# A change to a kernel

A Trainium2 kernel in raw Bass. Each change is traced through the code before it is run; then its result is given, and at the end why.

## The inputs

From the reference program:

~~~python
kernel_name = 'mk_gnn_ffn_d1_gnn_r8_d13a0a'
~~~

The reference program's inputs, by name, type and shape:

~~~text
x: float32 [6250, 256]
src: int32 [206250]
dst: int32 [206250]
edge_type_8: int32 [206250]
node_type_5: int32 [6250]
L0_gnn_basis0: float32 [4, 256, 256]
L0_gnn_comp0: float32 [8, 4]
L0_gnn_root0: float32 [256, 256]
L0_gnn_bias0: float32 [256]
L0_gnn_basis1: float32 [4, 256, 256]
L0_gnn_comp1: float32 [8, 4]
L0_gnn_root1: float32 [256, 256]
L0_gnn_bias1: float32 [256]
L0_gnn_lin_w: float32 [5, 256, 256]
L0_gnn_lin_b: float32 [5, 256]
L0_ffn_gamma: float32 [256]
L0_ffn_beta: float32 [256]
L0_ffn_Wr: float32 [256, 8]
L0_ffn_br: float32 [8]
L0_ffn_W1: float32 [8, 256, 512]
L0_ffn_b1: float32 [8, 512]
L0_ffn_W2: float32 [8, 512, 256]
L0_ffn_b2: float32 [8, 256]
~~~

## The kernel

This version passes the check below. Parts that the changes do not touch are left out, as marked.

~~~python
from contextlib import ExitStack
import math
import concourse.bass as bass
from concourse import mybir
ALU = mybir.AluOpType
ACT = mybir.ActivationFunctionType
AX = mybir.AxisListType
F32 = mybir.dt.float32
BF16 = mybir.dt.bfloat16
I32 = mybir.dt.int32
U32 = mybir.dt.uint32
P = 128
N, D, E, R, NBASIS, TYPES = 6250, 256, 206250, 8, 4, 5
EXPERTS, HID = 8, 512
EPS = 1e-5
HALVES = D // P
HCH = HID // P
BD = 64
SLOTS = BD * R
BLOCKS = -(-N // BD)
PAIRS = -(-N // P)
NPAD = PAIRS * P
LAST = N - (PAIRS - 1) * P
MEAN = E / N
START = 1
RUN = 3
TILES = 18
CAP = TILES * P
EROWS, ECOLS = 125, E // 125
EWINDOWS = E // CAP + 2
PADLEN, PADROWS = EWINDOWS * CAP - E, 6
PADKEY = float(BLOCKS * SLOTS)
GROUP = 7
GROUPS = PAIRS // GROUP
PARTS = 3
MROWS = BLOCKS * SLOTS + 2 * P
MCOLS = D + 1
def tile_windows():
    out = []
    for k in range(TILES):
        a, b = P * k / MEAN, (P * k + P - 1) / MEAN
        spread = 4.5 * math.sqrt(MEAN - 1) / MEAN
        out.append((max(0, math.floor(a - spread * math.sqrt(a) - 0.5)),
                    min(BD, math.ceil(b + spread * math.sqrt(b) + 0.5) + 1)))
    return out
WIN = tile_windows()
HOT_AT = [R * sum(hi - lo for lo, hi in WIN[:k]) for k in range(TILES + 1)]
HOT_MAX = R * max(hi - lo for lo, hi in WIN)
class Chain:
    def __init__(self, eng, sem):
        self.eng, self.sem, self.base, self.n = eng, sem, 0, 0
    def begin(self, base):
        self.base, self.n = base, 0
    def link(self, ins):
        self.n += 1
        ins.then_inc(self.sem, 1)
        self.eng.wait_ge(self.sem, self.base + self.n)
def build(nc, x, src, dst, etype, ntype, basis0, comp0, root0, bias0, basis1, comp1, root1, bias1,
          lin_w, lin_b, gamma, beta, Wr, br, W1, b1, W2, b2, out):
    with ExitStack() as ctx:
        def sb(name, shape, dt):
            return ctx.enter_context(nc.sbuf_tensor(name, shape, dt))
        def sem(name):
            return ctx.enter_context(nc.semaphore(name))
        def dram(name, shape, dt):
            return nc.dram_tensor(name, shape, dt, kind="Internal").ap()
        key_d = dram("key_d", (EWINDOWS * CAP,), F32)
        src_d = dram("src_d", (EWINDOWS * CAP,), F32)
        table = [dram("table0", (NPAD, PARTS * D), BF16), dram("table1", (NPAD, PARTS * D), BF16)]
        idx_d = dram("idx_d", (P, BLOCKS, TILES), I32)
        rel_d = dram("rel_d", (P, BLOCKS, TILES), F32)
        inv_d = dram("inv_d", (BLOCKS, SLOTS), F32)
        featT = sb("featT", [P, HALVES, NPAD], F32)
        slot = sb("slot", [P, TILES, PARTS * D], BF16)
        wrel = sb("wrel", [P, R, HALVES, D], F32)
        scaled = sb("scaled", [P, HALVES, R, P], F32)
        basis = scaled[:, :, :, :].rearrange("p a r n -> p (a r n)").rearrange(
            "p (b k e) -> p b k e", b=NBASIS, k=HALVES)
        ffn_w = sb("ffn_w", [P, HALVES * EXPERTS * HID + EXPERTS * HCH * D], F32)
        w1_sb = ffn_w[:, 0:HALVES * EXPERTS * HID].rearrange("p (e k h) -> p e k h", e=EXPERTS, k=HALVES)
        w2_sb = ffn_w[:, HALVES * EXPERTS * HID:].rearrange("p (e c d) -> p e c d", e=EXPERTS, c=HCH)
        linw_sb = sb("linw_sb", [P, TYPES, HALVES, D], F32)
        root_sb = sb("root_sb", [P, HALVES, D], F32)
        wr_sb = sb("wr_sb", [P, HALVES, EXPERTS], F32)
# ... lines 85 to 92 left out
        ident = sb("ident", [P, P], F32)
        ones_b = sb("ones_b", [P, P], BF16)
        ones_f = sb("ones_f", [P, P], F32)
# ... lines 96 to 115 left out
        idle = sb("idle", [P, 1], F32)
# ... lines 117 to 126 left out
        o = sb("o", [P, D], F32)
        def carve(t, at, n):
            return t[:, at:at + n]
        GW = GROUP * D
        xg = [carve(ffn_w, i * GW, GW).rearrange("p (t d) -> p t d", t=GROUP) for i in range(2)]
# ... lines 132 to 141 left out
        early = slot[:, :, :].rearrange("p t d -> p (t d)").bitcast(F32)
# ... lines 143 to 149 left out
        rel_all = hot[:, :, :].rearrange("p a c -> p (a c)").bitcast(F32)[:, 0:BLOCKS * TILES].rearrange(
            "p (b t) -> p b t", t=TILES)
        padt = [inv[0:PADROWS, :, :].rearrange("p a c -> p (a c)")[:, 0:PADLEN // PADROWS],
                act[0:PADROWS, :, :, :].rearrange("p a c n -> p (a c n)")[:, 0:PADLEN // PADROWS]]
        limit_col = sb("limit_col", [P, 1], F32)
        limit_row = x1[:, 0:BLOCKS]
        before = x1[:, P:P + BLOCKS]
        found = sb("found", [P, 4], F32)
        row_i = sb("row_i", [P, 1], I32)
        start_i = sb("start_i", [P, 1], I32)
        bank = [ctx.enter_context(nc.psum_tensor(f"bank{i}", [P, 512], F32)) for i in range(8)]
        S = bank[0:2]
        T, T2, C = bank[2], bank[3], bank[4]
        HP = bank[4:6]
        YP = bank[6:8]
        raw_in = [sem(f"raw_in{i}") for i in range(3)]
        s_const = sem("s_const")
        weights_in = sem("weights_in")
        basis_in = [sem(f"basis_in{i}") for i in range(2)]
        ffn_in = sem("ffn_in")
# ... lines 170 to 172 left out
        s_count = sem("s_count")
        row_ready = sem("row_ready")
        rows_in = sem("rows_in")
        start_ready = sem("start_ready")
        win_in = sem("win_in")
        win_rel = sem("win_rel")
        win_T = sem("win_T")
        win_copied = sem("win_copied")
        tables_ready = sem("tables_ready")
        tables_out = sem("tables_out")
        pool_waited = sem("pool_waited")
        s_dve = sem("s_dve")
        s_wrel = sem("s_wrel")
        xg_in = [sem(f"xg_in{i}") for i in range(2)]
        g_stat = sem("g_stat")
        g_norm = sem("g_norm")
        g_var = sem("g_var")
        g_std = sem("g_std")
        ln_var = sem("ln_var")
        ln_std = sem("ln_std")
        margin_done = sem("margin_done")
# ... lines 194 to 200 left out
        g_out = [sem(f"g_out{i}") for i in range(2)]
        idx_in = [sem(f"idx_in{i}") for i in range(2)]
        gathered = [sem(f"gathered{k}") for k in range(TILES)]
        used = {k: sem(f"used{k}") for k in range(RUN - 1, TILES, RUN)}
        hot_ready = sem("hot_ready")
        sc_ready = sem("sc_ready")
# ... lines 207 to 214 left out
        parts_out = sem("parts_out")
# ... lines 216 to 228 left out
        wfT_done = sem("wfT_done")
        h_ps = sem("h_ps")
        h_act = sem("h_act")
        y_ps = sem("y_ps")
        y_acc = sem("y_acc")
        b2_ps = sem("b2_ps")
        o_done = sem("o_done")
        out_done = sem("out_done")
        N_WEIGHTS = 12
        def summed(eng, G, h, back=0):
            eng.wait_ge(used[TILES - 1], G * 2 + (START + h + 1 - back))
        block = ctx.enter_context(nc.Block())
        x_g = x[0:(GROUPS - 1) * GROUP * P, :].rearrange("(g t p) d -> g p t d", t=GROUP, p=P)
        tab_g = table[0].rearrange("(g t p) d -> g p t d", t=GROUP, p=P)
        tab_p = table[1].rearrange("(g p) d -> g p d", p=P)
        inv_p = inv_d.rearrange("(g a) s -> g a s", a=2)
        @block.sync
        def _(sp):
            for q in (relu_done, rest_done, o_done, mid_done, lo_done, znT_done, lin_acc, *used.values()):
                sp.sem_inc(q, START)
            for i, a in enumerate((dst, etype, src)):
                sp.dma_start(raw[:, i, :], a.rearrange("(p c) -> p c", p=EROWS)).then_inc(raw_in[i], 16)
            def load_group(i, g):
                if not isinstance(g, int) or g >= 2:
                    sp.wait_ge(g_norm, g - 1)
                if isinstance(g, int) and g == GROUPS - 1:
                    base = g * GROUP * P
                    sp.dma_start(xg[i][:, 0:GROUP - 1, :], x[base:base + (GROUP - 1) * P, :].rearrange(
                        "(t p) d -> p t d", p=P)).then_inc(xg_in[i], 16)
                    sp.dma_start(xg[i][0:LAST, GROUP - 1, :], x[N - LAST:N, :]).then_inc(xg_in[i], 16)
                else:
                    src_ap = x_g[g] if isinstance(g, int) else x_g[bass.ds(g, 1), :, :, :].rearrange(
                        "a p t d -> (a p) t d")
                    sp.dma_start(xg[i], src_ap).then_inc(xg_in[i], 16)
            load_group(0, 0)
            load_group(1, 1)
# ... lines 265 to 284 left out
            def store_group(i, g):
                sp.wait_ge(g_hi, g + 1)
                sp.wait_ge(g_mid, g + 1)
                sp.wait_ge(g_lo, g + 1)
                dst_ap = tab_g[g] if isinstance(g, int) else tab_g[bass.ds(g, 1), :, :, :].rearrange(
                    "a p t d -> (a p) t d")
                sp.dma_start(dst_ap, gparts[i].rearrange("p t q d -> p t (q d)")).then_inc(g_out[i], 16)
            with sp.Fori(0, (GROUPS - 1) // 2 - 1) as g2:
                for i in range(2):
                    store_group(i, g2 * 2 + i)
                    load_group(i, g2 * 2 + i + 2)
            store_group(0, GROUPS - 3)
            load_group(0, GROUPS - 1)
            store_group(1, GROUPS - 2)
            store_group(0, GROUPS - 1)
            sp.wait_ge(tables_ready, 1)
            sp.dma_start(idx_d, idx_all[:, :, :]).then_inc(tables_out, 16)
            sp.dma_start(rel_d, rel_all).then_inc(tables_out, 16)
            sp.wait_ge(tables_out, 32)
            def load_edges(h, G, p):
                summed(sp, G, h, back=2)
                b = p * 2 + h
                cut = bass.ds(b, 1)
                sp.dma_start(idx[:, h, :], idx_d[:, cut, :].rearrange("p a t -> p (a t)")).then_inc(idx_in[h], 16)
                sp.dma_start(rel[:, h, :], rel_d[:, cut, :].rearrange("p a t -> p (a t)")).then_inc(idx_in[h], 16)
            def store_inv(p):
                sp.wait_ge(sc_ready, p * 2 + 2)
                sp.dma_start(inv_p[bass.ds(p, 1), :, :], inv[0:1, :, :]).then_inc(inv_out, 16)
            for h in range(2):
                load_edges(h, 0, 0)
            with sp.Fori(1, PAIRS) as p:
                for h in range(2):
                    load_edges(h, p, p)
                store_inv(p - 1)
            store_inv(PAIRS - 1)
            for i in range(2):
                sp.wait_ge(g_out[i], 16 * (4 - i))
            sp.wait_ge(g_Tc, GROUPS)
            sp.dma_start(w1_sb.rearrange("p e k h -> p (e k) h"),
# ... lines 324 to 332 left out
            def load_inv(h, G, p):
                sp.wait_ge(sc_ready, (G * 2 + h) - 1)
                sp.dma_start(inv[:, h, :], inv_p[bass.ds(p, 1), h, :].rearrange(
                    "a s -> (a s)").partition_broadcast(P)).then_inc(inv_in[h], 16)
            def load_nodes(p, n=P):
                sp.wait_ge(lin_acc, START + 6 * p)
                at = bass.ds(p * P, n)
                sp.dma_start(xcur[0:n, :], x[at, :]).then_inc(node_in, 16)
                sp.dma_start(ntcol[0:n, :], ntype[at].rearrange("(p a) -> p a", a=1)).then_inc(node_in, 16)
                sp.dma_start(ntrow[:, 0:n], ntype[at].partition_broadcast(TYPES)).then_inc(node_in, 16)
            for h in range(2):
                load_edges(h, PAIRS, 0)
                load_inv(h, PAIRS, 0)
            with sp.Fori(1, PAIRS) as p:
                for h in range(2):
                    load_edges(h, p + PAIRS, p)
                    load_inv(h, p + PAIRS, p)
                load_nodes(p - 1)
            load_nodes(PAIRS - 1, LAST)
            sp.wait_ge(out_done, 16 * PAIRS)
        @block.gpsimd
        def _(gp):
            def plain():
                gp.sem_inc(pool_waited, 1)
            gp.memset(padt[0], PADKEY)
            gp.memset(padt[1], 0.0).then_inc(s_const, 1)
# ... lines 359 to 369 left out
            gp.iota(pid[:, :], [[0, 1]], base=0, channel_multiplier=1, allow_small_or_imprecise_dtypes=True)
            gp.memset(ident[:, :], 0.0).then_inc(s_const, 1)
            gp.wait_ge(s_const, 2)
            gp.affine_select(out=ident[:, :], in_=ident[:, :], compare_op=ALU.not_equal, fill=1.0, base=0,
                             pattern=[[-1, P]], channel_multiplier=1).then_inc(s_const, 1)
            gp.wait_ge(row_ready, 1)
            gp.wait_ge(edges_out, 64)
            gp.indirect_dma_start(out=rows, out_offset=None, in_=key_d[0:E].rearrange("(p c) -> p c", c=ECOLS),
                                  in_offset=bass.IndirectOffsetOnAxis(ap=row_i[0:BLOCKS, 0:1], axis=0)).then_inc(rows_in, 16)
            gp.wait_ge(start_ready, 1)
            for i, a in enumerate((key_d, src_d)):
                gp.indirect_dma_start(out=win[:, i, :], out_offset=None,
                                      in_=a.rearrange("(p c) -> p c", c=CAP),
                                      in_offset=bass.IndirectOffsetOnAxis(ap=start_i[0:BLOCKS, 0:1], axis=1)).then_inc(win_in, 16)
            def mid(i, g):
                gp.wait_ge(g_rest, g + 1)
                gp.wait_ge(g_out[i], 16 * ((g - i) // 2) if isinstance(g, int) else 8 * (g - i))
                gp.tensor_copy(gparts[i][:, :, 1, :], grest).then_inc(g_mid, 1)
            mid(0, 0)
            mid(1, 1)
            with gp.Fori(1, (GROUPS - 1) // 2) as g2:
                for i in range(2):
                    gp.wait_ge(g_rest, g2 * 2 + i + 1)
                    gp.wait_ge(g_out[i], g2 * 16)
                    plain()
                    gp.tensor_copy(gparts[i][:, :, 1, :], grest).then_inc(g_mid, 1)
            mid(0, GROUPS - 1)
            def gathers(layer, G):
                blocks = [gp.snap(G * 2 + (START + h)) for h in range(2)]
                for h in range(2):
                    n = blocks[h]
                    gp.wait_ge(idx_in[h], G * 32 + 32)
                    for k in range(TILES):
                        if k % RUN == 0:
                            gp.wait_ge(used[k + RUN - 1], n)
                            plain()
                        gp.indirect_dma_start(out=slot[:, k, :], out_offset=None, in_=table[layer],
                                              in_offset=bass.IndirectOffsetOnAxis(ap=idx[:, h, k:k + 1], axis=0)).then_inc(gathered[k], 16)
            for i in range(2):
                gp.wait_ge(g_out[i], 16 * (4 - i))
            with gp.Fori(0, PAIRS) as p:
                gathers(0, p)
            gp.wait_ge(parts_out, 16 * PAIRS)
            with gp.Fori(PAIRS, 2 * PAIRS) as p:
                gathers(1, p)
        @block.scalar
        def _(act_):
            sc = nc.scalar
            def norm_group(i, g):
                act_.wait_ge(g_var, g + 1)
                sc.activation(gvar[:, :], gvar[:, :], ACT.Sqrt, bias=eps_col[:, :]).then_inc(g_std, 1)
                act_.wait_ge(g_stat, g + 1)
                if not isinstance(g, int) or g >= 2:
                    act_.wait_ge(g_Tc, g - 1)
# ... lines 424 to 429 left out
                if not isinstance(g, int) or g >= 2:
                    act_.wait_ge(g_out[i], 8 * (g - i))
                sc.activation(gparts[i][:, :, 0, :], xn[i], ACT.Copy).then_inc(g_hi, 1)
                for j in range(4):
# ... lines 434 to 446 left out
            act_.wait_ge(weights_in, 16 * N_WEIGHTS)
            def relu(layer, G, p):
                act_.wait_ge(tr_done, G + 1)
                if layer == 0:
                    act_.wait_ge(hT_done, p)
                    act_.wait_ge(feat_saved, p)
                for k in range(HALVES):
                    last = sc.activation(hcur[:, k, :], T[:, k * P:(k + 1) * P], ACT.Relu,
                                         bias=bias_sb[layer][:, k:k + 1])
                last.then_inc(relu_done, 1)
            def publish(p):
                act_.wait_ge(hT_done, p + 1)
                act_.wait_ge(parts_out, p * 16)
                sc.activation(parts[:, 0, :], T2[:, 0:D], ACT.Copy).then_inc(hi_done, 1)
                act_.wait_ge(rest_done, START + p + 1)
                sc.activation(parts[:, 1, :], rest[:, :], ACT.Copy).then_inc(mid_done, 1)
                act_.wait_ge(lo_done, START + p + 1)
                act_.wait_ge(mid_done, START + p + 1)
                act_.dma_start(tab_p[bass.ds(p, 1), :, :].rearrange("a p d -> (a p) d"),
                               parts[:, :, :].rearrange("p q d -> p (q d)")).then_inc(parts_out, 16)
            relu(0, 0, 0)
            publish(0)
# ... lines 469 to 471 left out
            def dense(p, n=P):
# ... lines 473 to 484 left out
                for e in range(EXPERTS):
# ... lines 486 to 492 left out
                    if e == 4:
                        act_.wait_ge(wfT_ps, p + 1)
                        sc.activation(wfT[:, :], T2[0:EXPERTS, 256:256 + P], ACT.Copy).then_inc(wfT_done, 1)
                act_.wait_ge(o_done, START + p + 1)
                act_.dma_start(out[bass.ds(p * P, n), :], o[0:n, :]).then_inc(out_done, 16)
            dense(0)
            with act_.Fori(1, PAIRS - 1) as p:
                dense(p)
            dense(PAIRS - 1, LAST)
            act_.wait_ge(out_done, 16 * PAIRS)
        @block.vector
        def _(dve):
            v = nc.vector
            ch = Chain(dve, s_dve)
            def plain():
                v.memset(idle[:, :], 0.0)
            dve.wait_ge(s_const, 3)
            for i in range(3):
                dve.wait_ge(raw_in[i], 16)
            v.scalar_tensor_tensor(out=edge_f[:, 0, :], in0=raw[:, 0, :], scalar=float(R), in1=raw[:, 1, :],
                                   op0=ALU.mult, op1=ALU.add).then_inc(edges_f, 1)
            v.tensor_copy(edge_f[:, 1, :], raw[:, 2, :]).then_inc(edges_f, 1)
            dve.wait_ge(edges_f, 2)
            v.tensor_scalar(before[0:EROWS, :], limit_row[0:EROWS, :], edge_f[:, 0, 0:1], None,
                            ALU.is_gt).then_inc(s_before, 1)
            dve.wait_ge(s_count, 1)
            B = slice(0, BLOCKS)
            ch.link(v.tensor_scalar(found[B, 0:1], T[B, 0:1], -1.0, 0.0, ALU.add, ALU.max))
            v.tensor_copy(row_i[B, :], found[B, 0:1]).then_inc(row_ready, 1)
            dve.wait_ge(rows_in, 16)
            ch.link(v.tensor_scalar(rows, rows, limit_col[B, 0:1], None, ALU.is_lt))
            ch.link(v.tensor_reduce(found[B, 1:2], rows, AX.X, ALU.add))
            ch.link(v.scalar_tensor_tensor(out=found[B, 2:3], in0=found[B, 0:1], scalar=float(ECOLS),
                                           in1=found[B, 1:2], op0=ALU.mult, op1=ALU.add))
            v.tensor_copy(start_i[B, :], found[B, 2:3]).then_inc(start_ready, 1)
            def group(i, g):
                dve.wait_ge(xg_in[i], 8 * (g - i) + 16 + (16 if isinstance(g, int) and g == GROUPS - 1 else 0))
# ... lines 530 to 541 left out
                v.scalar_tensor_tensor(out=gshift[:, i, :], in0=gmv[:, :, 0], scalar=-1.0,
                                       in1=grstd[:, i, :], op0=ALU.mult, op1=ALU.mult).then_inc(g_stat, 1)
                dve.wait_ge(g_hi, g + 1)
                dve.wait_ge(g_mid, g)
                dve.wait_ge(g_lo, g)
                v.tensor_tensor(grest, xn[i], gparts[i][:, :, 0, :], ALU.subtract).then_inc(g_rest, 1)
                dve.wait_ge(g_mid, g + 1)
                v.tensor_tensor(gparts[i][:, :, 2, :], grest, gparts[i][:, :, 1, :],
                                ALU.subtract).then_inc(g_lo, 1)
            GL = 3
            ch0 = ch.n
# ... lines 553 to 562 left out
            v.tensor_scalar(win[:, 0, :], win[:, 0, :], limit_col[B, 0:1], None,
                            ALU.subtract).then_inc(win_rel, 1)
            for j in range(TILES // 2):
                dve.wait_ge(win_T, j + 1)
                for a in range(2):
                    k = 2 * j + a
                    pb = bank[4 + j % 2][:, a * 256:a * 256 + BLOCKS]
                    pi = bank[4 + j % 2][:, a * 256 + P:a * 256 + P + BLOCKS]
                    v.tensor_scalar(rel_all[:, :, k], pb, float(-R * WIN[k][0]), None, ALU.add)
                    last = v.tensor_copy(idx_all[:, :, k], pi)
                last.then_inc(win_copied, 1)
            dve.wait_ge(win_copied, TILES // 2)
            v.memset(found[:, 3:4], 0.0).then_inc(tables_ready, 1)
            def relations(layer):
                dve.wait_ge(basis_in[layer], 16 * (layer + 1))
                for b in range(NBASIS):
                    for r in range(R):
                        s = comp_sb[layer][:, r * NBASIS + b:r * NBASIS + b + 1]
                        if b == 0:
                            last = v.tensor_scalar(wrel[:, r, :, :], basis[:, b, :, :], s, None, ALU.mult)
                        else:
                            last = v.scalar_tensor_tensor(out=wrel[:, r, :, :], in0=basis[:, b, :, :], scalar=s,
                                                          in1=wrel[:, r, :, :], op0=ALU.mult, op1=ALU.add)
                    ch.link(last) if b < NBASIS - 1 else last.then_inc(s_wrel, 1)
            def one_hots(h, G):
                dve.wait_ge(idx_in[h], G * 32 + 32)
                summed(dve, G, h, back=2)
                for k in range(TILES):
                    w = HOT_AT[k + 1] - HOT_AT[k]
                    last = v.tensor_scalar(hot[:, h, HOT_AT[k]:HOT_AT[k + 1]], iota_b[:, 0:w],
                                           rel[:, h, k:k + 1], None, ALU.is_equal)
                last.then_inc(hot_ready, 1)
            def scale(layer, h, G, p):
                summed(dve, G, h)
                iv = inv[:, h, :]
# ... lines 598 to 604 left out
                for k in range(HALVES):
                    last = v.tensor_tensor(
                        scaled[:, k, :, h * BD:(h + 1) * BD].rearrange("p r n -> p n r"),
                        S[k][:, :].rearrange("p (n r) -> p n r", r=R),
                        iv.rearrange("p (n r) -> p n r", r=R), ALU.mult)
                last.then_inc(sc_ready, 1)
            def save(p):
                dve.wait_ge(relu_done, START + p + 1)
                v.tensor_copy(featT[:, :, bass.ds(p * P, P)], hcur[:, :, :]).then_inc(feat_saved, 1)
                dve.wait_ge(hi_done, p + 1)
                dve.wait_ge(mid_done, START + p)
                dve.wait_ge(lo_done, START + p)
                v.tensor_tensor(rest[:, :], T2[:, 0:D], parts[:, 0, :], ALU.subtract).then_inc(rest_done, 1)
                dve.wait_ge(mid_done, START + p + 1)
                v.tensor_tensor(parts[:, 2, :], rest[:, :], parts[:, 1, :], ALU.subtract).then_inc(lo_done, 1)
            def layer_norm(dst_, src_, count):
                plain()
                ch.link(v.bn_stats(stats[:, :], src_))
                plain()
                v.bn_aggr(mv[:, :], stats[:, :]).then_inc(ln_var, 1)
                dve.wait_ge(ln_std, count)
                ch.link(v.reciprocal(rstd[:, :], std[:, :]))
                return v.tensor_scalar(dst_, src_, mv[:, 0:1], rstd[:, 0:1], ALU.subtract, ALU.mult)
            def typed(p):
                dve.wait_ge(node_in, p * 48 + 48)
                v.tensor_scalar(tmask[:, :], iota8[:, 0:TYPES], ntcol[:, 0:1], None, ALU.is_equal)
                v.tensor_scalar(tmaskT[:, :], ntrow[:, :], pid[0:TYPES, 0:1], None,
                                ALU.is_equal).then_inc(mask_done, 1)
                dve.wait_ge(mask_done, p + 1)
                dve.wait_ge(o_done, START + p)
                for j in range(TYPES + 1):
# ... lines 636 to 638 left out
                    v.scalar_tensor_tensor(out=x1[:, :], in0=YP[j % 2][:, 0:D], scalar=s, in1=acc[:, :],
                                           op0=ALU.mult, op1=ALU.add).then_inc(lin_acc, 1)
                    dve.wait_ge(lin_acc, START + p * 6 + j + 1)
                dve.wait_ge(znT_done, START + p)
                ch.link(layer_norm(zn[:, :], x1[:, :], p * 2 + 1))
                layer_norm(zn[:, :], zn[:, :], p * 2 + 2).then_inc(zn_done, 1)
            def route(p):
# ... lines 646 to 652 left out
                v.tensor_copy(topf[:, :], topi[:, 0:2])
                v.tensor_tensor(soft[:, 0:1], top[:, 0:1], top[:, 1:2], ALU.subtract).then_inc(margin_done, 1)
                dve.wait_ge(tanh_done, p + 1)
                v.tensor_scalar(soft[:, 2:3], soft[:, 1:2], 0.5, 0.5, ALU.mult, ALU.add)
                ch.link(v.tensor_scalar(soft[:, 3:4], soft[:, 1:2], -0.5, 0.5, ALU.mult, ALU.add))
                v.tensor_scalar(wfull[:, 0, :], iota8[:, :], topf[:, 0:1], soft[:, 2:3], ALU.is_equal, ALU.mult)
                ch.link(v.tensor_scalar(wfull[:, 1, :], iota8[:, :], topf[:, 1:2], soft[:, 3:4],
                                        ALU.is_equal, ALU.mult))
                v.tensor_tensor(wfull[:, 0, :], wfull[:, 0, :], wfull[:, 1, :], ALU.add).then_inc(wf_done, 1)
                dve.wait_ge(wf_done, p + 1)
            def mix(p):
                for e in range(EXPERTS):
                    dve.wait_ge(y_ps, p * EXPERTS + e + 1)
                    acc = x1 if e == 0 else o
                    v.scalar_tensor_tensor(out=o[:, :], in0=YP[e % 2][:, 0:D], scalar=wfull[:, 0, e:e + 1],
                                           in1=acc[:, :], op0=ALU.mult, op1=ALU.add).then_inc(y_acc, 1)
                    dve.wait_ge(y_acc, p * EXPERTS + e + 1)
                dve.wait_ge(b2_ps, p + 1)
                v.tensor_tensor(o[:, :], o[:, :], T[:, 0:D], ALU.add).then_inc(o_done, 1)
            def layer_steps(layer):
                g0 = layer * PAIRS
                one_hots(0, g0)
                one_hots(1, g0)
                scale(layer, 0, g0, 0)
                one_hots(0, g0 + 1)
                scale(layer, 1, g0, 0)
                one_hots(1, g0 + 1)
                base = ch.base + ch.n
                def body(p, more=True):
                    G = p + g0
                    scale(layer, 0, G, p)
                    if more:
                        one_hots(0, G + 1)
                    if layer == 0:
                        scale(layer, 1, G, p)
                        if more:
                            one_hots(1, G + 1)
                        save(p - 1)
                    else:
                        typed(p - 1)
                        scale(layer, 1, G, p)
                        if more:
                            one_hots(1, G + 1)
                        route(p - 1)
                        mix(p - 1)
                per = 4 if layer == 0 else 5 + 4
                with dve.Fori(1, PAIRS - 1) as p:
                    ch.begin(p * per + (base - per))
                    body(p)
                    assert ch.n == per, ch.n
                ch.begin(base + per * (PAIRS - 2))
                body(PAIRS - 1, more=False)
                if layer == 0:
                    save(PAIRS - 1)
                else:
                    typed(PAIRS - 1)
                    route(PAIRS - 1)
                    mix(PAIRS - 1)
            dve.wait_ge(weights_in, 16 * N_WEIGHTS)
            dve.wait_ge(tables_out, 32)
            relations(0)
            layer_steps(0)
            relations(1)
            layer_steps(1)
        @block.tensor
        def _(pe):
            t = nc.tensor
            pe.wait_ge(s_const, 3)
            pe.wait_ge(s_before, 1)
            t.matmul(T[0:BLOCKS, 0:1], before[0:EROWS, :], ones_f[0:EROWS, 0:1], start=True,
                     stop=True).then_inc(s_count, 1)
            def turn_group(i, g):
                pe.wait_ge(g_norm, g + 1)
                pe.wait_ge(g_Tc, g)
                for j in range(4):
                    n = min(4, 2 * GROUP - 4 * j) // 2
                    for k in range(HALVES):
                        for a in range(n):
                            last = t.transpose(bank[j][:, (k * n + a) * P:(k * n + a + 1) * P],
                                               xn[i][:, 2 * j + a, k * P:(k + 1) * P], ident[:, :])
                    last.then_inc(g_T, 1)
# ... lines 734 to 741 left out
            for j in range(TILES // 2):
                if j >= 2:
                    pe.wait_ge(win_copied, j - 1)
                for a in range(2):
                    k = 2 * j + a
                    t.transpose(bank[4 + j % 2][:, a * 256:a * 256 + BLOCKS], win[:, 0, k * P:(k + 1) * P],
                                ident[0:BLOCKS, 0:BLOCKS])
                    last = t.transpose(bank[4 + j % 2][:, a * 256 + P:a * 256 + P + BLOCKS],
                                       win[:, 1, k * P:(k + 1) * P], ident[0:BLOCKS, 0:BLOCKS])
                last.then_inc(win_T, 1)
            pe.wait_ge(win_copied, TILES // 2)
            def aggregate(layer, h, G):
                pe.wait_ge(hot_ready, G * 2 + h + 1)
                pe.wait_ge(sc_ready, G * 2 + h)
                full = pe.snap(G * 32 + (h * 16 + 16)) if not isinstance(G, int) else G * 32 + h * 16 + 16
                for k in range(TILES):
                    lo, hi = WIN[k]
                    oh = hot[:, h, HOT_AT[k]:HOT_AT[k + 1]]
                    pe.wait_ge(gathered[k], full)
                    if layer == 0:
                        t.matmul(C[:, R * lo:R * hi], ones_b[:, :], oh, start=(k == 0), stop=(k == TILES - 1),
                                 skip_group_check=True)
                    for f in range(HALVES):
                        for q in range(PARTS):
                            last = t.matmul(S[f][:, R * lo:R * hi],
                                            slot[:, k, q * D + f * P:q * D + (f + 1) * P], oh,
                                            start=(k == 0 and q == 0), stop=(k == TILES - 1 and q == PARTS - 1),
                                            skip_group_check=True)
                    if k % RUN == RUN - 1:
                        last.then_inc(used[k], 1)
            def transform(layer, G, p):
                pe.wait_ge(sc_ready, G * 2 + 2)
                if layer == 0:
                    pe.wait_ge(relu_done, START + p)
                else:
                    pe.wait_ge(o_done, START + p)
                for o_ in range(HALVES):
                    n = 0
                    for k in range(HALVES):
                        t.matmul(T[:, o_ * P:(o_ + 1) * P], root_sb[:, k, o_ * P:(o_ + 1) * P],
                                 featT[:, k, bass.ds(p * P, P)], start=(k == 0), stop=False)
                        for r in range(R):
                            n += 1
                            last = t.matmul(T[:, o_ * P:(o_ + 1) * P], wrel[:, r, k, o_ * P:(o_ + 1) * P],
                                            scaled[:, k, r, :], start=False, stop=(n == R * HALVES))
                last.then_inc(tr_done, 1)
            def turn(p):
                pe.wait_ge(relu_done, START + p + 1)
                pe.wait_ge(rest_done, START + p)
                for k in range(HALVES):
                    last = t.transpose(T2[:, k * P:(k + 1) * P], hcur[:, k, :], ident[:, :])
                last.then_inc(hT_done, 1)
            def typed(p):
                pe.wait_ge(relu_done, START + p + (PAIRS + 1))
                pe.wait_ge(mask_done, p + 1)
                for j in range(TYPES + 1):
                    if j >= 2:
                        pe.wait_ge(lin_acc, START + p * 6 + (j - 1))
                    Y = YP[j % 2][:, 0:D]
# ... lines 801 to 806 left out
            def experts(p):
# ... lines 808 to 812 left out
                for k in range(HALVES):
                    t.matmul(T[:, 0:EXPERTS], xnT[:, k, :], wr_sb[:, k, :], start=(k == 0), stop=False)
                t.matmul(T[:, 0:EXPERTS], ones_f[0:1, :], br_sb[:, :], start=False, stop=True).then_inc(lg_done, 1)
                def up(e):
                    if e >= 2:
                        pe.wait_ge(h_act, p * EXPERTS + (e - 1))
                    for c in range(HCH):
                        for k in range(HALVES):
                            last = t.matmul(HP[e % 2][:, c * P:(c + 1) * P], w1_sb[:, e, k, c * P:(c + 1) * P],
                                            xnT[:, k, :], start=(k == 0), stop=(k == HALVES - 1))
                    last.then_inc(h_ps, 1)
                def down(e):
                    pe.wait_ge(h_act, p * EXPERTS + (e + 1))
                    if e >= 2:
                        pe.wait_ge(y_acc, p * EXPERTS + (e - 1))
                    else:
                        pe.wait_ge(lin_acc, START + p * 6 + 6)
                    for c in range(HCH):
                        last = t.matmul(YP[e % 2][:, 0:D], act[:, e % 2, c, :], w2_sb[:, e, c, :],
                                        start=(c == 0), stop=(c == HCH - 1))
                    last.then_inc(y_ps, 1)
                up(0)
                up(1)
                for e in range(EXPERTS):
                    down(e)
                    if e + 2 < EXPERTS:
                        up(e + 2)
                    if e == 1:
                        pe.wait_ge(wf_done, p + 1)
                        t.transpose(T2[0:EXPERTS, 256:256 + P], wfull[:, 0, :], ident[:, :]).then_inc(wfT_ps, 1)
                    if e == 5:
                        pe.wait_ge(wfT_done, p + 1)
                        t.matmul(T[:, 0:D], wfT[:, :], b2_sb[:, :], start=True, stop=True).then_inc(b2_ps, 1)
            pe.wait_ge(g_Tc, GROUPS)
            pe.wait_ge(weights_in, 16 * N_WEIGHTS)
            aggregate(0, 0, 0)
            aggregate(0, 1, 0)
            pe.wait_ge(s_wrel, 1)
            with pe.Fori(1, PAIRS) as p:
                aggregate(0, 0, p)
                transform(0, p - 1, p - 1)
                aggregate(0, 1, p)
                turn(p - 1)
            transform(0, PAIRS - 1, PAIRS - 1)
            turn(PAIRS - 1)
            aggregate(1, 0, PAIRS)
            aggregate(1, 1, PAIRS)
            pe.wait_ge(s_wrel, 2)
            pe.wait_ge(basis_in[1], 32)
            pe.wait_ge(ffn_in, 48)
            pe.wait_ge(feat_saved, PAIRS)
            with pe.Fori(1, PAIRS) as p:
                aggregate(1, 0, p + PAIRS)
                transform(1, p + (PAIRS - 1), p - 1)
                typed(p - 1)
# ... lines 868 to 872 left out
_INS = ['x', 'src', 'dst', 'edge_type_8', 'node_type_5', 'L0_gnn_basis0', 'L0_gnn_comp0', 'L0_gnn_root0',
# ... lines 874 to 876 left out
def kernel(**inputs):
# ... lines 878 to 883 left out
    for name in _INS:
        a = _np.ascontiguousarray(inputs[name])
        arrays[f"in_{name}_dram"] = a
        args.append(nc.dram_tensor(f"in_{name}_dram", a.shape, _mybir.dt.from_np(a.dtype), kind="ExternalInput").ap())
    args.append(nc.dram_tensor("out_0_dram", (N, D), _mybir.dt.float32, kind="ExternalOutput").ap())
# ... lines 889 to 892 left out
~~~

## The check

Each version is built for the chip and then run in the instruction-level simulator with its race detector on. The run must end, and the outputs must be finite and agree with the reference within bounds. A version can fail by a data race, a semaphore race, a deadlock, NaN or inf, wrong values, a read of memory that it has not written, or a refusal by the build. The simulator fills memory that was never written with NaN and refuses most reads of bytes that still belong to an earlier tile.

## Change 1, to the kernel above

~~~diff
--- before.py
+++ after.py
@@ -33,7 +33,10 @@
 GROUP = 7
 GROUPS = PAIRS // GROUP
 PARTS = 3
-MROWS = BLOCKS * SLOTS + 2 * P
+MROWS = (BLOCKS + 1) * SLOTS
+SPARE = BLOCKS * SLOTS + P
+STEPS = -(-E // P)
+QUADS = SLOTS // P
 MCOLS = D + 1
 def tile_windows():
     out = []
@@ -70,6 +73,7 @@
         idx_d = dram("idx_d", (P, BLOCKS, TILES), I32)
         rel_d = dram("rel_d", (P, BLOCKS, TILES), F32)
         inv_d = dram("inv_d", (BLOCKS, SLOTS), F32)
+        sums_d = dram("sums_d", (MROWS, MCOLS), F32)
         featT = sb("featT", [P, HALVES, NPAD], F32)
         slot = sb("slot", [P, TILES, PARTS * D], BF16)
         wrel = sb("wrel", [P, R, HALVES, D], F32)
@@ -157,6 +161,22 @@
         found = sb("found", [P, 4], F32)
         row_i = sb("row_i", [P, 1], I32)
         start_i = sb("start_i", [P, 1], I32)
+        MW = QUADS * MCOLS
+        sums_sb = [carve(early, i * MW, MW).rearrange("p (q c) -> p q c", q=QUADS) for i in range(2)]
+        zeros = carve(early, 2 * MW, MW)
+        g_rows = carve(early, 3 * MW, PARTS * D // 2).bitcast(BF16)
+        g_sum = carve(early, 3 * MW + 384, MCOLS)
+        same = carve(early, 3 * MW + 648, P // 2).bitcast(BF16)
+        below = carve(early, 3 * MW + 712, P)
+        before_me = carve(early, 3 * MW + 840, P)
+        g_key = carve(early, 3 * MW + 968, 1)
+        g_srcf = carve(early, 3 * MW + 969, 1)
+        g_src = carve(early, 3 * MW + 970, 1).bitcast(I32)
+        g_dest = carve(early, 3 * MW + 971, 1).bitcast(I32)
+        g_tmp = carve(early, 3 * MW + 972, 3)
+        spare_row = carve(early, 3 * MW + 975, 1)
+        in_window = xg[0].rearrange("p t d -> p (t d)")[:, 0:BLOCKS * TILES].rearrange("p (b t) -> p b t", t=TILES)
+        general_i = sb("general_i", [1, 1], I32)
         bank = [ctx.enter_context(nc.psum_tensor(f"bank{i}", [P, 512], F32)) for i in range(8)]
         S = bank[0:2]
         T, T2, C = bank[2], bank[3], bank[4]
@@ -179,8 +199,11 @@
         win_T = sem("win_T")
         win_copied = sem("win_copied")
         tables_ready = sem("tables_ready")
+        same_ready = sem("same_ready")
+        s_general = sem("s_general")
         tables_out = sem("tables_out")
         pool_waited = sem("pool_waited")
+        sp_waited = sem("sp_waited")
         s_dve = sem("s_dve")
         s_wrel = sem("s_wrel")
         xg_in = [sem(f"xg_in{i}") for i in range(2)]
@@ -235,8 +258,26 @@
         o_done = sem("o_done")
         out_done = sem("out_done")
         N_WEIGHTS = 12
+        matched = sem("matched")
+        matched_sum = sem("matched_sum")
+        general_known = sem("general_known")
+        zeros_made = sem("zeros_made")
+        below_made = sem("below_made")
+        sums_cleared = sem("sums_cleared")
+        edge_in = sem("edge_in")
+        edge_idx = sem("edge_idx")
+        key_row = sem("key_row")
+        dest_ready = sem("dest_ready")
+        edge_rows = sem("edge_rows")
+        edge_sum = sem("edge_sum")
+        edge_sum_out = sem("edge_sum_out")
+        added = sem("added")
+        sums_in = [sem(f"sums_in{i}") for i in range(2)]
         def summed(eng, G, h, back=0):
             eng.wait_ge(used[TILES - 1], G * 2 + (START + h + 1 - back))
+        def is_general(eng):
+            eng.wait_ge(general_known, 1)
+            return eng.value_load(general_i[0:1, 0:1], min_val=0, max_val=1)
         block = ctx.enter_context(nc.Block())
         x_g = x[0:(GROUPS - 1) * GROUP * P, :].rearrange("(g t p) d -> g p t d", t=GROUP, p=P)
         tab_g = table[0].rearrange("(g t p) d -> g p t d", t=GROUP, p=P)
@@ -301,15 +342,42 @@
             sp.dma_start(idx_d, idx_all[:, :, :]).then_inc(tables_out, 16)
             sp.dma_start(rel_d, rel_all).then_inc(tables_out, 16)
             sp.wait_ge(tables_out, 32)
+            general = is_general(sp)
+            def plain():
+                sp.sem_inc(sp_waited, 1)
             def load_edges(h, G, p):
                 summed(sp, G, h, back=2)
+                plain()
                 b = p * 2 + h
+                with sp.If(general):
+                    sp.dma_start(sums_sb[h], sums_d[bass.ds(b * SLOTS, SLOTS), :].rearrange(
+                        "(q p) c -> p q c", p=P)).then_inc(sums_in[h], 16)
+                with sp.Else():
+                    load_tables(h, b)
+            def general_sums(layer):
+                sp.wait_ge(zeros_made, layer + 1)
+                with sp.Fori(layer * (BLOCKS + 1), (layer + 1) * (BLOCKS + 1)) as b:
+                    at = b - layer * (BLOCKS + 1)
+                    sp.dma_start(sums_d[bass.ds(at * SLOTS, SLOTS), :].rearrange("(p q) c -> p (q c)", p=P),
+                                 zeros).then_inc(sums_cleared, 16)
+                    sp.wait_ge(sums_cleared, b * 16 + 16)
+                    plain()
+                with sp.Fori(0, STEPS) as i:
+                    for v, a in ((g_key, key_d), (g_srcf, src_d)):
+                        sp.dma_start(v, a[bass.ds(i * P, P)].rearrange("(p a) -> p a", a=1)).then_inc(edge_in, 16)
+                    sp.wait_ge(added, i * 16 + (layer * STEPS * 16 + 16))
+                    plain()
+            def load_tables(h, b):
                 cut = bass.ds(b, 1)
                 sp.dma_start(idx[:, h, :], idx_d[:, cut, :].rearrange("p a t -> p (a t)")).then_inc(idx_in[h], 16)
                 sp.dma_start(rel[:, h, :], rel_d[:, cut, :].rearrange("p a t -> p (a t)")).then_inc(idx_in[h], 16)
             def store_inv(p):
                 sp.wait_ge(sc_ready, p * 2 + 2)
                 sp.dma_start(inv_p[bass.ds(p, 1), :, :], inv[0:1, :, :]).then_inc(inv_out, 16)
+            with sp.If(general):
+                for i in range(2):
+                    sp.wait_ge(g_out[i], 16 * (4 - i))
+                general_sums(0)
             for h in range(2):
                 load_edges(h, 0, 0)
             with sp.Fori(1, PAIRS) as p:
@@ -340,6 +408,9 @@
                 sp.dma_start(xcur[0:n, :], x[at, :]).then_inc(node_in, 16)
                 sp.dma_start(ntcol[0:n, :], ntype[at].rearrange("(p a) -> p a", a=1)).then_inc(node_in, 16)
                 sp.dma_start(ntrow[:, 0:n], ntype[at].partition_broadcast(TYPES)).then_inc(node_in, 16)
+            with sp.If(general):
+                sp.wait_ge(parts_out, 16 * PAIRS)
+                general_sums(1)
             for h in range(2):
                 load_edges(h, PAIRS, 0)
                 load_inv(h, PAIRS, 0)
@@ -405,13 +476,41 @@
                             plain()
                         gp.indirect_dma_start(out=slot[:, k, :], out_offset=None, in_=table[layer],
                                               in_offset=bass.IndirectOffsetOnAxis(ap=idx[:, h, k:k + 1], axis=0)).then_inc(gathered[k], 16)
+            def general_sums(layer):
+                gp.memset(zeros, 0.0)
+                gp.memset(below, 0.0).then_inc(zeros_made, 1)
+                gp.wait_ge(zeros_made, layer + 1)
+                gp.iota(spare_row, [[0, 1]], base=SPARE, channel_multiplier=1,
+                        allow_small_or_imprecise_dtypes=True)
+                gp.affine_select(out=below, in_=below, compare_op=ALU.is_ge, fill=1.0, base=0,
+                                 pattern=[[1, P]], channel_multiplier=-1).then_inc(below_made, 1)
+                with gp.Fori(0, STEPS) as i:
+                    n = i + layer * STEPS
+                    gp.wait_ge(edge_idx, n + 1)
+                    plain()
+                    gp.indirect_dma_start(out=g_rows, out_offset=None, in_=table[layer],
+                                          in_offset=bass.IndirectOffsetOnAxis(ap=g_src, axis=0)).then_inc(edge_rows, 16)
+                    gp.wait_ge(dest_ready, n + 1)
+                    plain()
+                    gp.wait_ge(edge_sum_out, n + 1)
+                    plain()
+                    gp.indirect_dma_start(out=sums_d, out_offset=bass.IndirectOffsetOnAxis(ap=g_dest, axis=0),
+                                          in_=g_sum, in_offset=None, compute_op=ALU.add).then_inc(added, 16)
+                    gp.wait_ge(added, n * 16 + 16)
+                    plain()
             for i in range(2):
                 gp.wait_ge(g_out[i], 16 * (4 - i))
-            with gp.Fori(0, PAIRS) as p:
-                gathers(0, p)
-            gp.wait_ge(parts_out, 16 * PAIRS)
-            with gp.Fori(PAIRS, 2 * PAIRS) as p:
-                gathers(1, p)
+            general = is_general(gp)
+            with gp.If(general):
+                general_sums(0)
+                gp.wait_ge(parts_out, 16 * PAIRS)
+                general_sums(1)
+            with gp.Else():
+                with gp.Fori(0, PAIRS) as p:
+                    gathers(0, p)
+                gp.wait_ge(parts_out, 16 * PAIRS)
+                with gp.Fori(PAIRS, 2 * PAIRS) as p:
+                    gathers(1, p)
         @block.scalar
         def _(act_):
             sc = nc.scalar
@@ -504,6 +603,7 @@
         def _(dve):
             v = nc.vector
             ch = Chain(dve, s_dve)
+            chg = Chain(dve, s_general)
             def plain():
                 v.memset(idle[:, :], 0.0)
             dve.wait_ge(s_const, 3)
@@ -572,7 +672,37 @@
                     last = v.tensor_copy(idx_all[:, :, k], pi)
                 last.then_inc(win_copied, 1)
             dve.wait_ge(win_copied, TILES // 2)
-            v.memset(found[:, 3:4], 0.0).then_inc(tables_ready, 1)
+            ch.begin(ch.base + ch.n)
+            ch.link(v.tensor_scalar(in_window, rel_all, 0.0, None, ALU.is_ge))
+            for k in range(TILES):
+                last = v.scalar_tensor_tensor(out=in_window[:, :, k], in0=rel_all[:, :, k],
+                                              scalar=float(HOT_AT[k + 1] - HOT_AT[k]), in1=in_window[:, :, k],
+                                              op0=ALU.is_lt, op1=ALU.mult)
+            ch.link(last)
+            v.tensor_reduce(found[:, 3:4], in_window, AX.XY, ALU.add).then_inc(matched, 1)
+            dve.wait_ge(matched_sum, 1)
+            v.tensor_scalar(general_i[:, :], C[0:1, 0:1], float(E), None, ALU.is_lt).then_inc(general_known, 1)
+            v.memset(idle[:, :], 0.0).then_inc(tables_ready, 1)
+            general = is_general(dve)
+            def general_sums(layer):
+                dve.wait_ge(below_made, layer + 1)
+                with dve.Fori(0, STEPS) as i:
+                    n = i + layer * STEPS
+                    chg.begin(n * 3)
+                    dve.wait_ge(edge_in, n * 32 + 32)
+                    v.tensor_copy(g_src, g_srcf).then_inc(edge_idx, 1)
+                    dve.wait_ge(key_row, n + 1)
+                    chg.link(v.tensor_scalar(same, T[:, 0:P], g_key, None, ALU.is_equal))
+                    chg.link(v.tensor_tensor(before_me, same, below, ALU.mult))
+                    v.tensor_reduce(g_tmp[:, 0:1], before_me, AX.X, ALU.add).then_inc(same_ready, 1)
+                    dve.wait_ge(same_ready, n + 1)
+                    v.tensor_scalar(g_tmp[:, 1:2], g_tmp[:, 0:1], 0.5, None, ALU.is_lt)
+                    chg.link(v.tensor_tensor(g_tmp[:, 2:3], g_key, spare_row, ALU.subtract))
+                    v.scalar_tensor_tensor(out=g_dest, in0=g_tmp[:, 2:3], scalar=g_tmp[:, 1:2], in1=spare_row,
+                                           op0=ALU.mult, op1=ALU.add).then_inc(dest_ready, 1)
+                    dve.wait_ge(edge_sum, n + 1)
+                    v.tensor_copy(g_sum, T2[:, 0:MCOLS]).then_inc(edge_sum_out, 1)
+                    assert chg.n == 3
             def relations(layer):
                 dve.wait_ge(basis_in[layer], 16 * (layer + 1))
                 for b in range(NBASIS):
@@ -585,6 +715,11 @@
                                                           in1=wrel[:, r, :, :], op0=ALU.mult, op1=ALU.add)
                     ch.link(last) if b < NBASIS - 1 else last.then_inc(s_wrel, 1)
             def one_hots(h, G):
+                with dve.If(general):
+                    pass
+                with dve.Else():
+                    one_hots_fast(h, G)
+            def one_hots_fast(h, G):
                 dve.wait_ge(idx_in[h], G * 32 + 32)
                 summed(dve, G, h, back=2)
                 for k in range(TILES):
@@ -710,8 +845,12 @@
                     mix(PAIRS - 1)
             dve.wait_ge(weights_in, 16 * N_WEIGHTS)
             dve.wait_ge(tables_out, 32)
+            with dve.If(general):
+                general_sums(0)
             relations(0)
             layer_steps(0)
+            with dve.If(general):
+                general_sums(1)
             relations(1)
             layer_steps(1)
         @block.tensor
@@ -750,9 +889,38 @@
                                        win[:, 1, k * P:(k + 1) * P], ident[0:BLOCKS, 0:BLOCKS])
                 last.then_inc(win_T, 1)
             pe.wait_ge(win_copied, TILES // 2)
+            pe.wait_ge(matched, 1)
+            t.matmul(C[0:1, 0:1], found[:, 3:4], ones_f[:, 0:1], start=True, stop=True).then_inc(matched_sum, 1)
+            general = is_general(pe)
+            def general_sums(layer):
+                with pe.Fori(0, STEPS) as i:
+                    n = i + layer * STEPS
+                    pe.wait_ge(edge_in, n * 32 + 32)
+                    t.matmul(T[:, 0:P], g_key.broadcast_to([P, P]), ident[:, :], start=True,
+                             stop=True).then_inc(key_row, 1)
+                    pe.wait_ge(same_ready, n + 1)
+                    pe.wait_ge(edge_rows, n * 16 + 16)
+                    t.matmul(T2[:, D:MCOLS], same, ones_b[:, 0:1], start=True, stop=True)
+                    for q in range(PARTS):
+                        last = t.matmul(T2[:, 0:D], same, g_rows[:, q * D:(q + 1) * D], start=(q == 0),
+                                        stop=(q == PARTS - 1))
+                    last.then_inc(edge_sum, 1)
             def aggregate(layer, h, G):
+                pe.wait_ge(sc_ready, G * 2 + h)
+                with pe.If(general):
+                    pe.wait_ge(sums_in[h], G * 16 + 16)
+                    for q in range(QUADS):
+                        at = slice(q * P, (q + 1) * P)
+                        if layer == 0:
+                            t.matmul(C[:, at], sums_sb[h][:, q, D:MCOLS].broadcast_to([P, P]), ident[:, :],
+                                     start=True, stop=True)
+                        for f in range(HALVES):
+                            last = t.transpose(S[f][:, at], sums_sb[h][:, q, f * P:(f + 1) * P], ident[:, :])
+                    last.then_inc(used[TILES - 1], 1)
+                with pe.Else():
+                    aggregate_fast(layer, h, G)
+            def aggregate_fast(layer, h, G):
                 pe.wait_ge(hot_ready, G * 2 + h + 1)
-                pe.wait_ge(sc_ready, G * 2 + h)
                 full = pe.snap(G * 32 + (h * 16 + 16)) if not isinstance(G, int) else G * 32 + h * 16 + 16
                 for k in range(TILES):
                     lo, hi = WIN[k]
@@ -845,6 +1013,8 @@
                         t.matmul(T[:, 0:D], wfT[:, :], b2_sb[:, :], start=True, stop=True).then_inc(b2_ps, 1)
             pe.wait_ge(g_Tc, GROUPS)
             pe.wait_ge(weights_in, 16 * N_WEIGHTS)
+            with pe.If(general):
+                general_sums(0)
             aggregate(0, 0, 0)
             aggregate(0, 1, 0)
             pe.wait_ge(s_wrel, 1)
@@ -855,6 +1025,8 @@
                 turn(p - 1)
             transform(0, PAIRS - 1, PAIRS - 1)
             turn(PAIRS - 1)
+            with pe.If(general):
+                general_sums(1)
             aggregate(1, 0, PAIRS)
             aggregate(1, 1, PAIRS)
             pe.wait_ge(s_wrel, 2)
~~~

### Trace

1. Hunks in order.
 - Constants: MROWS becomes 99*512 = 50688. SPARE = 50304, STEPS = 1612, QUADS = 4.
 - DRAM `sums_d` (50688, 257) F32.
 - Views over `early` (the slot buffer), `in_window` over `xg[0]`, and a new tensor `general_i`.
 - About 19 semaphores, plus `is_general`.
 - SP: a value load, a branch in `load_edges`, `general_sums`, and `sp_waited` increments.
 - Pool: `general_sums`, with the gathers moved under Else.
 - DVE: a match count, `general_i`, a branch in `one_hots`, and `general_sums`.
 - PE: a count matmul into C (bank 4), branches in `aggregate`, and `general_sums`.

2. Sizes. `early` holds 18*768 bf16 = 6912 fp32 words. MW = 4*257 = 1028, so the scratch starts at 3084. It holds g_rows 0..384, g_sum 384..641, same 648..712, below 712..840, before_me 840..968, then single columns up to 976. The end is 4060, below 6912, and the pieces do not overlap. `in_window` needs 98*18 = 1764 words and `xg[0]` has 7*256 = 1792. Only `general_i` is new SBUF, 4 bytes of payload. The growth is small and the full total cannot be formed. Everything fits by the printed lines.

3. Semaphore count. `gathered` takes 18, `used` 6, and the other printed names are well under 100. Nineteen more stay below the 256 the Trainium skill gives in its overview.

4. Who still uses `xg[0]` when DVE writes `in_window`? The last group (g=6) uses i=0. ACT's normalisation of it raises `g_norm`. PE's `turn_group` waits `g_norm, g + 1` before its transposes, and the window transposes raising `win_T` follow on the in-order PE. DVE waited for `win_T` up to 9. Could `xn` be the same bytes? `load_group` overwrites `xg[i]` after only `g_norm`, while PE may still be reading `xn`, so the passing code needs them distinct. The later `w1_sb` DMA is issued on SP behind `tables_ready`, which DVE raises after the reduction has been consumed through `matched_sum`. Ordered on both sides.

5. The count chain. `ch.begin(ch.base + ch.n)` keeps the total. The two links add two, and `layer_steps` later computes `base = ch.base + ch.n`. The hidden lines 553 to 562 set the earlier base and are not guessed. The first link completes before the column ops read `in_window`. Each of the 18 ops touches its own column and the last one is linked. Then the reduction reads `in_window` and raises `matched`. `rel_all` writes were waited for by `win_copied, TILES // 2`. Inputs are fp32 SBUF starting at partition 0, so the quadrant hazard does not arise.

6. Is the count right? For tile k, `rel_all` is key minus block limit minus R*lo, and the test is 0 <= rel < R*(hi-lo). Foreign edges have key offsets below 0 or at least 512, and the window never passes 512. Padding keys are 98*512, at least 512 even for block 97. Each edge counts once. Per partition the sum is at most 1764, and the total 206250 is below 2^24. With every edge inside its window the count equals E and `is_lt` writes 0, selecting the existing path. The passing kernel gives right values with those windows, so its checked inputs likely put every edge in one.

7. The count matmul: lhsT `found[:, 3:4]` is [128,1], rhs `ones_f[:, 0:1]` is [128,1], and out is C[0:1,0:1]. All 128 rows of column 3 are written by the reduction. Does bank 4 collide? PE waited `win_copied` 9 and DVE has no later read of the bank until `matched_sum`. PE then waits `general_known` inside `is_general`, so its first aggregate write to C follows DVE's read. `start=(k == 0)` clears the bank's bits again, so the leftover column 0 is overwritten.

8. Cycles in the preparation? DVE raises `matched`, PE waits for it and raises `matched_sum`, and DVE writes `general_i` and raises `general_known`, then `tables_ready`. SP reaches its own value load after `tables_out`. Pool reaches its load after the group outputs. No participant waits on a later one. Each reader of `general_i` waits `general_known, 1` first, and the value is never rewritten.

9. The fast loop. SP Else calls `load_tables(h, b)` with the same two DMAs, so `idx_in` gains 32 per G as before. The first trip has G=0, a middle one G=24, and the last layer-1 one G=97, where DVE and Pool wait 97*32+32 = 3136. This matches 98 loads. `sp_waited` is only incremented and nobody waits on it.

10. PE in `aggregate` now waits `sc_ready` before `hot_ready`. At G=0, h=0 the first threshold is 0. At G=0, h=1 it is 1, raised by `scale` for half 0, which depends on the first aggregate only. At G=1, h=0 it needs 2, while DVE issues one_hots(0,1) before scale 1, with no dependency back on this aggregate. Swapping two monotonic waits creates no cycle. `full` is snapped inside Else and used there, while `used[k]` still rises once per tile run.

11. DVE branches: `one_hots` has an empty If and the original body in Else. No chain link is inside it, so the `ch.n == per` assertions (4 and 9) still hold. Pool's two loops in Else keep the `parts_out` wait between layers.

12. General branch, which still must build. The broadcast `g_key` as stationary with `ident` gives out[m,n] = key[n], fp32 on both sides. `same` (bf16) pairs with bf16 `g_rows` and `ones_b`. T2 uses 257 columns, inside one bank, and the start on columns 0:D clears bits, not the finished column D. Key reads reach 1612*128 = 206336, below 91*2304 = 209664. The accumulate DMA is issued from Pool, as required by the Trainium skill's DMA page. Duplicates inside a step go to unique spare rows from 50304 to 50431, inside 50688. Its increments pair: edge_in 32 per step, added 16, chg 3.

13. Is the scratch over `slot` racing in that branch? SP clears from `zeros` after `zeros_made`, and each next edge load waits `added`. `added` follows `edge_sum_out`, after the PE and DVE readers. On the first edge PE could consume rows only after Pool's gather. The branch's large counts (edge_in up to 103168) matter only if it runs, which step 6 makes unlikely on the checked inputs.

14. Weighing: no certain fault appears. The riskiest new access is `in_window` over `xg[0]`, closed by `dve.wait_ge(win_T, j + 1)` before it and `tables_ready` after it. Residual doubt lies in builder handling of value loads, nested branches and stride-zero stationary operands. The expected result is a clean run on the fast path.

Verdict before the run: it passes the check (chance of passing: 77 in 100).

### Result

The version passed the check.

## Why change 1 passed

A near version failed with a data race:

~~~text
PsumBankConflict: PSUM bank conflict (core 0): PE WRITE(bank2) and the earlier Activation READ(bank2) both use PSUM bank 2, partitions 0-31, and nothing orders them: the earlier instruction is Activation instruction #117 and engine PE is only synchronized with Activation instructions through #111.
Prior Instruction I-1178 : ACT Activation out=[dt.float32@featT_set+12160:[[12544, 128], [1, 256]]] in=[dt.float32@bank2_set+256:[[512, 128], [1, 256]], 0, 1, 0] func=ActivationFunctionType.Copy 
[cut]
~~~

From that version to this one:

~~~diff
--- before.py
+++ after.py
@@ -682,5 +682,5 @@
             v.tensor_reduce(found[:, 3:4], in_window, AX.XY, ALU.add).then_inc(matched, 1)
             dve.wait_ge(matched_sum, 1)
-            v.tensor_scalar(general_i[:, :], T[0:1, 1:2], float(E), None, ALU.is_lt).then_inc(general_known, 1)
+            v.tensor_scalar(general_i[:, :], C[0:1, 0:1], float(E), None, ALU.is_lt).then_inc(general_known, 1)
             v.memset(idle[:, :], 0.0).then_inc(tables_ready, 1)
             general = is_general(dve)
@@ -891,5 +891,5 @@
             pe.wait_ge(win_copied, TILES // 2)
             pe.wait_ge(matched, 1)
-            t.matmul(T[0:1, 1:2], found[:, 3:4], ones_f[:, 0:1], start=True, stop=True).then_inc(matched_sum, 1)
+            t.matmul(C[0:1, 0:1], found[:, 3:4], ones_f[:, 0:1], start=True, stop=True).then_inc(matched_sum, 1)
             general = is_general(pe)
             def general_sums(layer):
~~~

The new count matmul is the easiest place to break, because it runs on PE before `pe.wait_ge(g_Tc, GROUPS)`. The group transposes fill `bank[j]` for j = 0 to 3. Activation's copies out of those banks into `featT` may still be pending when PE reaches the count.

This version writes `C[0:1, 0:1]`, which is bank 4. The printed earlier users there are the window transposes, and PE has passed `pe.wait_ge(win_copied, TILES // 2)`, so DVE has drained the bank. DVE reads the count after `matched_sum`. PE's `is_general` then waits `general_known` before any later write to `C`.

The near version differs only in using `T[0:1, 1:2]`, bank 2, for the matmul and for DVE's read. Its message names PE's write against Activation instruction #117, a Copy from `bank2_set` to `featT_set`, with PE synchronized only through #111. The printed part of the message does not name the PE instruction, but this matmul is the only PE write to bank 2 that the two versions do not share.

The deciding rule is in both the message and the Trainium skill's PSUM page: two engines on one bank and 32-partition quadrant need ordering, even at different columns. What the chip would do with either version was not run.

The trace in hindsight. Step 7 decided it: it put the count in bank 4, closed the earlier side with `win_copied` 9 and the later side with `general_known`. It did not mention Activation's pending reads of banks 0 to 3, which is what makes the choice of bank matter. Step 4's view that `xn` and `xg` are distinct is inferred, since the `xn` lines are left out. Step 5 leaves the hidden chain lines open. Step 14's doubt about value loads, nested branches and stride-zero operands is settled for the build. The general branch's values stay untested if, as step 6 argues, every edge falls in its window.

To carry over. When a small matmul is added before an engine's existing drain wait, list the last readers and writers of the chosen PSUM bank on every other engine and find the wait that covers each, whatever columns they use.
